# A change to a kernel

A Trainium2 kernel in raw Bass. Each change is traced through the code before it is run; then its result is given, and at the end why.

## The inputs

From the reference program:

~~~python
kernel_name = 'mk_decoder_preln_d1_seqx_r2_945b1c'
~~~

The reference program's inputs, by name, type and shape:

~~~text
x: float32 [4, 1024, 512]
ctx_1024: float32 [4, 64, 512]
mask_Bx1xSxS2_ik1: int32 [4, 1, 1024, 64]
L0_attn_W_qkv: float32 [512, 1536]
L0_attn_W_out: float32 [512, 512]
L0_attn_b_out: float32 [512]
L0_xattn_Wq: float32 [512, 512]
L0_xattn_bq: float32 [512]
L0_xattn_Wk: float32 [512, 512]
L0_xattn_bk: float32 [512]
L0_xattn_Wv: float32 [512, 512]
L0_xattn_bv: float32 [512]
L0_xattn_Wo: float32 [512, 512]
L0_ffn_w1: float32 [512, 2048]
L0_ffn_b1: float32 [2048]
L0_ffn_w2: float32 [2048, 512]
L0_ffn_b2: float32 [512]
~~~

## The kernel

This version passes the check below. Parts that the changes do not touch are left out, as marked.

~~~python
import concourse.bass as bass
from concourse import mybir
from contextlib import ExitStack
P = 128
BATCH, SEQ, E = 4, 1024, 512
EC = E // P
TILE = 512
NB = TILE // P
TILES = BATCH * SEQ // TILE
TILES_PER_BATCH = SEQ // TILE
KEYS = 64
HEADS, HEAD_DIM = 16, 32
PAIRS = HEADS // 2
# ... lines 14 to 22 left out
VALUE_BANK = (1, 2, 3, 4)
SCORE_BANK = (0, 1, 2, 3, 5, 6, 7, 0)
# ... lines 25 to 31 stand in the diff
    fp32, fp32r, i32 = mybir.dt.float32, mybir.dt.float32r, mybir.dt.int32
    ALU, ACT, AX = mybir.AluOpType, mybir.ActivationFunctionType, mybir.AxisListType
    def product(pe, out_ap, lhs, rhs, start, stop):
        pe.matmul(out_ap, lhs[1], rhs[0], start=start, stop=False)
        pe.matmul(out_ap, lhs[0], rhs[1], start=False, stop=False)
        return pe.matmul(out_ap, lhs[0], rhs[0], start=False, stop=stop)
    def f(ap):
        return ap.bitcast(fp32)
    def cols(n, width=P):
        return slice(n * width, (n + 1) * width)
    x_blocks = x.rearrange("b (n p) e -> (b n) p e", p=P)
    out_blocks = out.rearrange("b (n p) e -> (b n) p e", p=P)
    x2_dram = nc.dram_tensor("x2_dram", (TILES * NB, P, E), fp32).ap()
# ... lines 45 to 47 left out
    with whole:
        def names(stack):
            def sb(name, shape, dt=fp32):
                return stack.enter_context(nc.sbuf_tensor(name, shape, dt))
            def pair(name, shape):
                return sb(name + "_hi", shape, fp32r), sb(name + "_lo", shape, fp32r)
            def sem(name):
                return stack.enter_context(nc.semaphore(name))
            return sb, pair, sem
        def at(hl, *index):
            return tuple(part[(slice(None),) + index] for part in hl)
        sb, pair, sem = names(whole)
        bank = [whole.enter_context(nc.psum_tensor(f"bank{i}", [P, TILE], fp32)) for i in range(8)]
        ident = sb("ident", [P, P])
        resid = sb("resid", [P, 2, NB, E])
# ... lines 63 to 67 left out
        mv1, mv2, mv3 = sb("mv1", [P, NB, 2]), sb("mv2", [P, NB, 2]), sb("mv3", [P, NB, 2])
        ve1, ve2, ve3 = sb("ve1", [P, NB]), sb("ve2", [P, NB]), sb("ve3", [P, NB])
        rstd1, rstd2, rstd3 = sb("rstd1", [P, NB]), sb("rstd2", [P, NB]), sb("rstd3", [P, NB])
        minus_half = sb("minus_half", [P, NB])
        x_loaded = [sem(f"x_loaded{i}") for i in range(NB)]
        x2_stored = [sem(f"x2_stored{i}") for i in range(NB)]
        x2_loaded = [sem(f"x2_loaded{i}") for i in range(NB)]
        w1_loaded = [sem(f"w1_loaded{i}") for i in range(STAGES)]
        w2_loaded = [sem(f"w2_loaded{i}") for i in range(STAGES)]
        ln1, ln2, ln3 = (tuple(sem(f"{n}_{what}") for what in ("stats", "mv", "ve", "rstd", "ready"))
                         for n in ("ln1", "ln2", "ln3"))
        z1_ready, z2_ready, z3_ready = ln1[4], ln2[4], ln3[4]
        z1T_done, z1T_hi, z1T_lo = sem("z1T_done"), sem("z1T_hi"), sem("z1T_lo")
        z2T_done, z2T_hi, z2T_lo = sem("z2T_done"), sem("z2T_hi"), sem("z2T_lo")
        z3T_done, z3T_hi, z3T_lo = sem("z3T_done"), sem("z3T_hi"), sem("z3T_lo")
        filled = sem("filled")
        def chunks(ap):
            return ap.rearrange("p (c t) -> p c t", c=EC)
        def norm_stats(dve, rows_of, mv, ln, t):
            for i in range(NB):
                dve.bn_stats(stats[:, i, :], rows_of(i)).then_inc(ln[0], 1)
            dve.wait_ge(ln[0], NB * (t + 1))
            dve.nop(nofuse=True)
            for i in range(NB):
                dve.bn_aggr(mv[:, i, :], stats[:, i, :]).then_inc(ln[1], 1)
        def norm_rstd(pool, mv, ve, rstd, ln, t):
            pool.wait_ge(ln[1], NB * (t + 1))
            pool.nop(nofuse=True)
            pool.tensor_scalar(ve[:, :], mv[:, :, 1], LN_EPS, None, ALU.add).then_inc(ln[2], 1)
            pool.wait_ge(ln[2], t + 1)
            pool.tensor_tensor(rstd[:, :], ve[:, :], minus_half[:, :], ALU.pow).then_inc(ln[3], 1)
        def norm_rows(dve, rows_of, mv, rstd, ln, t):
            dve.wait_ge(ln[3], t + 1)
            for i in range(NB):
                dve.tensor_scalar(zn[:, i, :], rows_of(i), mv[:, i, 0:1], rstd[:, i:i + 1],
                                  ALU.subtract, ALU.mult).then_inc(ln[4], 1)
        def transposed_rows(pe, ready, t, i, to_bank, done):
            pe.wait_ge(ready, NB * t + i + 1)
            for c in range(EC):
                last = pe.transpose(bank[to_bank][:, cols(c)], zn[:, i, cols(c)], ident[:, :])
            last.then_inc(done, 1)
        def transpose_high(act, i, from_bank, done, made, t):
            act.wait_ge(done, NB * t + i + 1)
            act.activation(zT[0][:, :, cols(i)], chunks(bank[from_bank][:, :]), ACT.Copy).then_inc(made, 1)
        def transpose_low(dve, i, from_bank, hi_made, made, t):
            dve.wait_ge(hi_made, NB * t + i + 1)
            dve.tensor_tensor(zT[1][:, :, cols(i)], chunks(bank[from_bank][:, :]), f(zT[0][:, :, cols(i)]),
                              ALU.subtract).then_inc(made, 1)
        def load_ff_weights(sp, c):
            s = c % STAGES
            sp.dma_start(w1_raw[:, s, :, :], w1[:, cols(c)].rearrange("(c p) n -> p c n", p=P)
                         ).then_inc(w1_loaded[s], 16)
            sp.dma_start(w2_raw[:, s, :], w2[cols(c), :]).then_inc(w2_loaded[s], 16)
        def load_x2(sp, t, slot, i):
            sp.dma_start(resid[:, slot, i, :], x2_dram[t * NB + i, :, :]).then_inc(x2_loaded[i], 16)
        layer = ExitStack()
        with layer:
            sb, pair, sem = names(layer)
# ... lines 126 to 128 left out
            wo = pair("wo", [P, EC, E])
            x_in = sb("x_in", [P, NB, E])
            bq_col = sb("bq_col", [P, EC])
            bout_row = sb("bout_row", [P, E])
# ... lines 133 to 138 stand in the diff
            with setup:
                sb, pair, sem = names(setup)
                RAWS, PARTS = 2 * NB, 8
# ... lines 142 to 145 left out
                values = sb("values", [P, BATCH, E])
                bk_col = sb("bk_col", [P, EC])
                bv_row = sb("bv_row", [P, E])
                raw_loaded = [sem(f"raw_loaded{i}") for i in range(RAWS)]
                ctx_loaded, bias_loaded = sem("ctx_loaded"), sem("bias_loaded")
                split_hi, split_lo, split_lo_pool = sem("split_hi"), sem("split_lo"), sem("split_lo_pool")
                ctx_hi, ctx_lo = sem("ctx_hi"), sem("ctx_lo")
                shaped, part_used = sem("shaped"), sem("part_used")
# ... lines 154 to 160 stand in the diff
                for c in range(EC):
                    CHUNKS += [wqkvT[2 * E + c * P:2 * E + (c + 1) * P, :], woutT[cols(c), :]]
                CHUNKS += [w[cols(c), :] for w in (xwkT, xwvT, xwqT, xwoT) for c in range(EC)]
                FOLDED = 24
                TARGET = [at(part, n % PARTS) for n in range(FOLDED)]
                TARGET += [at(w, c) for w in (wq, wo) for c in range(EC)]
                with nc.Block() as block:
                    @block.sync
                    def _(sp):
# ... lines 170 to 182 left out
                        sp.wait_ge(keys_out, EC)
                        sp.dma_start(keys_dram.rearrange("b p n -> p b n"),
                                     keysT[:, :, :, :].rearrange("p b c k -> p b (c k)")).then_inc(kv_stored, 16)
# ... lines 186 to 192 stand in the diff
                            act.wait_ge(raw_loaded[n % RAWS], 16 * (n // RAWS + 1))
                            if PARTS <= n < FOLDED:
                                act.wait_ge(part_used, (n - PARTS) // 2 + 1)
                            act.activation(TARGET[n][0], raw(n), ACT.Copy).then_inc(split_hi, 1)
                        def evacuate_high(hl, banks, done, made):
                            act.wait_ge(done, 1)
                            for m in range(EC):
                                act.activation(hl[0][:, m, :], bank[banks + m][:, :], ACT.Copy).then_inc(made, 1)
# ... lines 201 to 215 left out
                        act.wait_ge(keys_done, 1)
                        for m in range(EC):
# ... lines 218 to 223 stand in the diff
                            dve.wait_ge(split_hi, n + 1)
                            dve.tensor_tensor(TARGET[n][1], raw(n), f(TARGET[n][0]), ALU.subtract
                                              ).then_inc(split_lo, 1)
                        def evacuate_low(hl, banks, hi, made):
                            for m in range(EC):
                                dve.wait_ge(hi, m + 1)
                                dve.tensor_tensor(hl[1][:, m, :], bank[banks + m][:, :], f(hl[0][:, m, :]),
# ... lines 231 to 243 left out
                        for i in range(NB):
                            dve.wait_ge(x_loaded[i], 16)
                        norm_stats(dve, lambda i: x_in[:, i, :], mv1, ln1, 0)
                        norm_rows(dve, lambda i: x_in[:, i, :], mv1, rstd1, ln1, 0)
                        dve.wait_ge(bias_loaded, 64)
                        dve.wait_ge(values_done, 1)
# ... lines 250 to 255 stand in the diff
                        pool.memset(causal[:, :], 0.0).then_inc(filled, 1)
                        pool.memset(minus_half[:, :], -0.5).then_inc(filled, 1)
# ... lines 258 to 260 left out
                        pool.affine_select(out=ident[:, :], in_=ident[:, :], compare_op=ALU.not_equal, fill=1.0,
                                           base=0, pattern=[[-1, P]], channel_multiplier=1).then_inc(shaped, 1)
                        pool.affine_select(out=causal[:, :], in_=causal[:, :], compare_op=ALU.is_ge, fill=MASKED,
                                           base=0, pattern=[[-1, P]], channel_multiplier=1).then_inc(shaped, 1)
                        norm_rstd(pool, mv1, ve1, rstd1, ln1, 0)
# ... lines 266 to 269 left out
                        pool.wait_ge(shaped, 2)
                        pool.wait_ge(split_lo_pool, len(CHUNKS) - FOLDED)
                    @block.tensor
                    def _(pe):
                        def fold(first_chunk, banks, done):
                            for c in range(EC):
                                n = first_chunk + 2 * c
                                pe.wait_ge(split_lo, n + 2)
                                for m in range(EC):
                                    last = product(pe, bank[banks + m][:, :], at(part, n % PARTS, cols(m)),
                                                   at(part, (n + 1) % PARTS), c == 0, c == EC - 1)
                                last.then_inc(part_used if c < EC - 1 else done, 1)
                                if c == EC - 1:
                                    pe.wait_ge(done, 1)
# ... lines 284 to 288 left out
                        for c in range(EC):
                            pe.wait_ge(split_lo, 16 + c + 1)
                            for m in range(EC):
                                last = product(pe, bank[m][:, 0:BATCH * KEYS], at(part, (16 + c) % PARTS, cols(m)),
                                               at(ctx2, c, slice(None), 0), c == 0, c == EC - 1)
                        last.then_inc(keys_done, 1)
                        pe.wait_ge(wvo_lo, EC)
                        for c in range(EC):
                            pe.wait_ge(split_lo, 20 + c + 1)
                            for b in range(BATCH):
# ... lines 299 to 304 stand in the diff
                yv = pair("yv", [P, EC, TILE])
                qo = pair("qo", [P, EC, TILE])
# ... lines 307 to 312 left out
                prob = sb("prob", [P, NB, P])
# ... lines 314 to 316 left out
                mask_loaded, mask_ready = sem("mask_loaded"), sem("mask_ready")
                y_done, s1_done, v_done, pT_done, pv_done = (
                    sem("y_done"), sem("s1_done"), sem("v_done"), sem("pT_done"), sem("pv_done"))
                q_done, s2_done, o_done, proj_done = sem("q_done"), sem("s2_done"), sem("o_done"), sem("proj_done")
                y_hi, v_hi, pT_hi, q_hi, o_hi = sem("y_hi"), sem("v_hi"), sem("pT_hi"), sem("q_hi"), sem("o_hi")
                y_lo, v_lo, pT_lo, q_lo, o_lo = sem("y_lo"), sem("v_lo"), sem("pT_lo"), sem("q_lo"), sem("o_lo")
                s1_masked, s1_max, s1_bias, s1_exp, s1_den, s1_rden, prob_ready = (
                    sem("s1_masked"), sem("s1_max"), sem("s1_bias"), sem("s1_exp"), sem("s1_den"),
                    sem("s1_rden"), sem("prob_ready"))
                s2_masked, attn_full, attn_lo = sem("s2_masked"), sem("attn_full"), sem("attn_lo")
                kv_loaded, kv_hi, kv_ready = sem("kv_loaded"), sem("kv_hi"), sem("kv_ready")
                x_biased, x1_ready, x2_ready = sem("x_biased"), sem("x1_ready"), sem("x2_ready")
# ... lines 329 to 338 left out
                def pipeline(engine, step):
                    step(0, None, 0)
                    step(1, 0, 1)
                    with engine.Fori(0, (TILES - 2) // 2) as n:
                        for u in range(2):
                            step(2 * n + u + 2, 2 * n + u + 1, u)
                    step(None, TILES - 1, 0)
                def first(t):
                    return isinstance(t, int) and t == 0
                with nc.Block() as block:
                    @block.sync
                    def _(sp):
# ... lines 351 to 354 left out
                        def load_kv(t):
                            batch = t // TILES_PER_BATCH
# ... lines 357 to 362 stand in the diff
                            for i in range(NB):
                                sp.wait_ge(x1_ready, NB * t + i + 1)
                                load_x(sp, t + 1, i)
                            sp.wait_ge(kv_ready, len(BLOCKS) * (t + 1))
# ... lines 367 to 377 stand in the diff
                            pool.wait_ge(attn_full, PAIRS * b + j + 1)
                            pool.tensor_tensor(attn[1][:, j % 4, :], act_in[:, j % 3, :], f(attn[0][:, j % 4, :]),
                                               ALU.subtract).then_inc(attn_lo, 1)
# ... lines 381 to 386 stand in the diff
                            if a is not None:
                                pool.wait_ge(z1_ready, NB * (a + 1))
                                for i in range(NB):
                                    pool.tensor_tensor(x_in[:, i, :], x_in[:, i, :], bout_row[:, :], ALU.add
                                                       ).then_inc(x_biased, 1)
                            if b is not None:
                                for j in range(4, 8):
# ... lines 394 to 401 stand in the diff
                        def y_high(a, m):
                            act.wait_ge(y_done, EC * a + m + 1)
                            act.activation(yv[0][:, m, :], bank[4 + m][:, :], ACT.Copy).then_inc(y_hi, 1)
                        def v_high(a, i):
                            act.wait_ge(v_done, NB * a + i + 1)
                            act.activation(yv[0][:, i, :], bank[VALUE_BANK[i]][:, :], ACT.Copy).then_inc(v_hi, 1)
                        def o_high(b, m):
                            act.wait_ge(o_done, EC * b + m + 1)
                            act.activation(qo[0][:, m, :], bank[OUT_BANK[m]][:, :], ACT.Copy).then_inc(o_hi, 1)
                        def silu(b, j):
                            act.wait_ge(s2_masked, PAIRS * b + j + 1)
                            act.activation(attn[0][:, j % 4, :], act_in[:, j % 3, :], ACT.Silu)
                            act.activation(act_in[:, j % 3, :], act_in[:, j % 3, :], ACT.Silu
                                           ).then_inc(attn_full, 1)
                        def step(a, b, par):
                            if b is not None:
# ... lines 418 to 420 left out
                                for m in range(EC):
# ... lines 422 to 428 stand in the diff
                                for j in range(4):
                                    silu(b, j)
                            if a is not None:
# ... lines 432 to 434 left out
                                for i in range(NB):
                                    act.activation(prob[:, i, :], prob[:, i, :], ACT.Exp, bias=nbias[:, i:i + 1],
                                                   scale=SELF_SCALE, accum_out=sums[:, i:i + 1]
                                                   ).then_inc(s1_exp, 1)
# ... lines 439 to 472 stand in the diff
                        def low(hl, m, from_bank, hi_made, made, value):
                            dve.wait_ge(hi_made, value)
                            dve.tensor_tensor(hl[1][:, m, :], bank[from_bank][:, :], f(hl[0][:, m, :]),
                                              ALU.subtract).then_inc(made, 1)
                        def v_low(a, i):
                            low(yv, i, VALUE_BANK[i], v_hi, v_lo, NB * a + i + 1)
                        def o_low(b, m):
                            low(qo, m, OUT_BANK[m], o_hi, o_lo, EC * b + m + 1)
                        def q_low(b, m):
                            dve.wait_ge(q_hi, EC * b + m + 1)
                            dve.scalar_tensor_tensor(qo[1][:, m, :], bank[m][:, :], bq_col[:, m:m + 1],
                                                     f(qo[0][:, m, :]), ALU.add, ALU.subtract).then_inc(q_lo, 1)
                        def mask_scores(b, j):
                            dve.wait_ge(s2_done, PAIRS * b + j + 1)
                            if j >= 3:
                                dve.wait_ge(attn_lo, PAIRS * b + j - 2)
                            dve.scalar_tensor_tensor(act_in[:, j % 3, :], bank[SCORE_BANK[j]][:, :], CROSS_SCALE,
                                                     mask_f[:, :], ALU.mult, ALU.mult).then_inc(s2_masked, 1)
                        def x1_rows(i, par):
                            return resid[:, par, i, :]
                        def step(a, b, par):
                            if a is not None and not first(a):
                                for i in range(NB):
# ... lines 496 to 501 stand in the diff
                                                  ).then_inc(mask_ready, 1)
# ... lines 503 to 506 left out
                                q_low(b, 1)
# ... lines 508 to 517 stand in the diff
                                dve.wait_ge(mask_ready, b + 1)
                                for j in range(4):
                                    mask_scores(b, j)
                            if a is not None:
# ... lines 522 to 524 left out
                                for i in range(NB):
                                    dve.tensor_tensor(prob[:, i, :], bank[0][:, cols(i)], causal[:, :], ALU.add
                                                      ).then_inc(s1_masked, 1)
                                dve.wait_ge(s1_masked, NB * (a + 1))
                                dve.reduce_max(nmax[:, :], prob[:, :, :], AX.X, negate=True).then_inc(s1_max, 1)
# ... lines 530 to 532 left out
                                v_low(a, 0)
                                v_low(a, 1)
# ... lines 535 to 539 left out
                                for i in range(NB):
                                    dve.tensor_scalar(prob[:, i, :], prob[:, i, :], rden[:, i:i + 1], None, ALU.mult
# ... lines 542 to 559 stand in the diff
                                    dve.wait_ge(pv_done, NB * a + i + 1)
                                    if b is not None and not first(b):
                                        dve.wait_ge(x2_stored[i], 16 * b)
                                    dve.tensor_tensor(x1_rows(i, par), bank[BLOCK_BANK[i]][:, :], x_in[:, i, :],
                                                      ALU.add).then_inc(x1_ready, 1)
                                dve.wait_ge(x1_ready, NB * (a + 1))
# ... lines 566 to 571 left out
                                dve.nop(nofuse=True)
                                for i in range(NB):
# ... lines 574 to 586 stand in the diff
                                                  resid[:, 1 - par, i, :], ALU.add).then_inc(x2_ready, 1)
                            if b is not None:
                                for i in range(3):
                                    second_residual(i)
                            if a is not None:
                                for i in range(NB):
# ... lines 593 to 605 stand in the diff
                            project(VALUE_BANK[i], lambda c: at(zT, c, cols(i)), lambda c: at(wvo, c), v_done)
                        def cross_scores(m):
                            rows = [cols(n, 2 * HEAD_DIM) for n in range(2)]
                            for hl_k, hl_q in ((1, 0), (0, 1), (0, 0)):
                                for n, r in enumerate(rows):
                                    last = pe.matmul(bank[SCORE_BANK[2 * m + n]][:, :], kb[hl_k][r, m, :],
                                                     qo[hl_q][r, m, :], start=(hl_k, hl_q) == (1, 0),
                                                     stop=(hl_k, hl_q) == (0, 0))
                                    if (hl_k, hl_q) == (0, 0):
                                        last.then_inc(s2_done, 1)
                        def cross_output(b, m):
                            pe.wait_ge(attn_lo, PAIRS * b + 2 * m + 2)
                            for n in range(2):
                                j = 2 * m + n
                                last = product(pe, bank[OUT_BANK[m]][:, :], at(vb, j), at(attn, j % 4),
# ... lines 621 to 628 stand in the diff
                                for m in range(EC):
# ... lines 630 to 636 stand in the diff
                                pe.wait_ge(kv_ready, len(BLOCKS) * (b + 1))
                                for m in range(2):
                                    pe.wait_ge(q_lo, EC * b + 2 * m + 2)
                                    cross_scores(m)
                            if a is not None:
# ... lines 642 to 661 stand in the diff
                                    pe.wait_ge(s1_masked, NB * (a + 1))
# ... lines 663 to 676 stand in the diff
                                    pe.wait_ge(s2_masked, PAIRS * (b + 1))
                                for i in range(NB):
                                    if i >= 2:
# ... lines 680 to 696 stand in the diff
                                for i in range(NB):
                                    transposed_rows(pe, z2_ready, a, i, BLOCK_BANK[i], z2T_done)
# ... lines 699 to 702 left out
        with feed:
            sb, pair, sem = names(feed)
# ... lines 705 to 710 left out
            out_stored = [sem(f"out_stored{i}") for i in range(NB)]
            b_loaded, x2_biased = sem("b_loaded"), sem("x2_biased")
            w1_hi, w1_lo, w2_hi, w2_lo = sem("w1_hi"), sem("w1_lo"), sem("w2_hi"), sem("w2_lo")
            up_done, hid_full, hid_lo, out_ready = sem("up_done"), sem("hid_full"), sem("hid_lo"), sem("out_ready")
            down_done, rows_done = sem("down_done"), sem("rows_done")
            DOWNS = FC - 1
            def feed_tiles(engine, step):
                step(0, True, 0)
                with engine.Fori(0, (TILES - 2) // 2) as n:
                    for u in range(2):
                        step(2 * n + u + 1, True, 1 - u)
                step(TILES - 1, False, 1)
            def splits_weights(t):
                return isinstance(t, int) and t == 0
            with nc.Block() as block:
                @block.sync
                def _(sp):
                    def step(t, more, par):
                        if splits_weights(t):
                            sp.dma_start(b1_col[:, :], b1).then_inc(b_loaded, 16)
# ... lines 731 to 741 stand in the diff
                                load_x2(sp, t + 1, 1 - par, i)
                        for i in range(NB):
                            sp.wait_ge(out_ready, NB * t + i + 1)
                            sp.dma_start(out_blocks[t * NB + i, :, :], resid[:, par, i, :]
                                         ).then_inc(out_stored[i], 16)
                    feed_tiles(sp, step)
                    for i in range(NB):
                        sp.wait_ge(out_stored[i], 16 * TILES)
                @block.gpsimd
# ... lines 751 to 756 stand in the diff
                    def split_w2(c):
                        s = c % STAGES
# ... lines 759 to 762 left out
                                           ).then_inc(w2_lo, 1)
                    def step(t, more, par):
# ... lines 765 to 775 stand in the diff
                    def split_w1(c):
                        act.wait_ge(w1_loaded[c % STAGES], 16 * (c // STAGES + 1))
                        act.activation(w1p[0][:, :, cols(c)], w1_raw[:, c % STAGES, :, :], ACT.Copy
                                       ).then_inc(w1_hi, 1)
                    def step(t, more, par):
                        for c in range(FC):
                            if splits_weights(t) and c + 2 < FC:
# ... lines 783 to 786 left out
                            act.activation(hid[0][:, c % 4, :], bank[4 + c % 3][:, :], ACT.Gelu,
# ... lines 788 to 790 left out
                            act.activation(gelu_out[:, c % 2, :], bank[4 + c % 3][:, :], ACT.Gelu,
# ... lines 792 to 800 left out
                def _(dve):
                    def split_w1(c):
                        dve.wait_ge(w1_hi, c + 1)
                        dve.tensor_tensor(w1p[1][:, :, cols(c)], w1_raw[:, c % STAGES, :, :],
                                          f(w1p[0][:, :, cols(c)]), ALU.subtract).then_inc(w1_lo, 1)
                    def step(t, more, par):
                        for c in range(FC):
                            if splits_weights(t) and c + 2 < FC:
                                split_w1(c + 2)
                            if c == 8 and more:
                                for i in range(NB):
                                    dve.wait_ge(x2_loaded[i], 16 * (t + 2))
                                dve.nop(nofuse=True)
                                norm_stats(dve, lambda i: resid[:, 1 - par, i, :], mv3, ln3, t + 1)
                            if c == 12 and more:
                                dve.wait_ge(z3T_done, NB * (t + 1))
# ... lines 817 to 823 left out
                        dve.wait_ge(x2_biased, NB * (t + 1))
# ... lines 825 to 832 left out
                def _(pe):
                    def up(t, c):
# ... lines 835 to 838 left out
                        for k in range(EC):
                            last = product(pe, bank[4 + c % 3][:, :], at(w1p, k, cols(c)), at(zT, k),
                                           k == 0, k == EC - 1)
                        last.then_inc(up_done, 1)
                    def down(t, c):
# ... lines 844 to 848 left out
                        for i in range(NB):
                            last = product(pe, bank[i][:, :], at(hid, c % 4, cols(i)), at(w2p, c),
                                           c == 0, c == FC - 1)
                            if c == FC - 1:
                                last.then_inc(rows_done, 1)
                        if c < FC - 1:
                            last.then_inc(down_done, 1)
                    def next_rows(t, i):
                        transposed_rows(pe, z3_ready, t + 1, i, LN3_BANK[i], z3T_done)
                    def step(t, more, par):
                        pe.wait_ge(z3T_lo, NB * (t + 1))
# ... lines 860 to 902 left out
~~~

## The check

Each version is built for the chip and then run in the instruction-level simulator with its race detector on. The run must end, and the outputs must be finite and agree with the reference within bounds. A version can fail by a data race, a semaphore race, a deadlock, NaN or inf, wrong values, a read of memory that it has not written, or a refusal by the build. The simulator fills memory that was never written with NaN and refuses most reads of bytes that still belong to an earlier tile.

## Change 1, to the kernel above

~~~diff
--- before.py
+++ after.py
@@ -25,7 +25,7 @@
 OUT_BANK = (3, 4, 5, 1)
 BLOCK_BANK = (6, 7, 0, 2)
 PROJ_BANK = (3, 4, 5, 1)
-FIRST_BANK = (2, 6, 7, 0)
+FIRST_BANK = (4, 5, 6, 7)
 LN3_BANK = (7, 5, 6, 4)
 def decoder_layer_program(nc, x, ctxT, mask, wqkvT, woutT, b_out, xwqT, bq, xwkT, bk, xwvT, bv, xwoT,
                           w1, b1, w2, b2, out):
@@ -133,6 +133,7 @@
             causal = sb("causal", [P, P])
             kb = pair("kb", [P, EC, P])
             vb = pair("vb", [P, PAIRS, P])
+            kv_stored = sem("kv_stored")
             def load_x(sp, t, i):
                 sp.dma_start(x_in[:, i, :], x_blocks[t * NB + i, :, :]).then_inc(x_loaded[i], 16)
             setup = ExitStack()
@@ -154,7 +155,7 @@
                 wqk_done, wvo_done, keys_done, values_done = (
                     sem("wqk_done"), sem("wvo_done"), sem("keys_done"), sem("values_done"))
                 wqk_hi, wqk_lo, wvo_hi, wvo_lo = sem("wqk_hi"), sem("wqk_lo"), sem("wvo_hi"), sem("wvo_lo")
-                keys_out, values_out, kv_stored = sem("keys_out"), sem("values_out"), sem("kv_stored")
+                keys_out, values_out = sem("keys_out"), sem("values_out")
                 def raw(n):
                     return resid[:, n % RAWS // NB, n % NB, :]
                 CHUNKS = [wqkvT[h * E + c * P:h * E + (c + 1) * P, :] for c in range(EC) for h in (0, 1)]
@@ -186,7 +187,6 @@
                         sp.wait_ge(values_out, BATCH)
                         sp.dma_start(values_dram.rearrange("b p n -> p b n"), values[:, :, :]
                                      ).then_inc(kv_stored, 16)
-                        sp.wait_ge(kv_stored, 32)
                     @block.scalar
                     def _(act):
                         def split_high(n):
@@ -218,6 +218,8 @@
                             act.activation(keysT[:, :, m, :], bank[m][:, 0:BATCH * KEYS].rearrange(
                                 "p (b k) -> p b k", b=BATCH), ACT.Identity, bias=bk_col[:, m:m + 1]
                                 ).then_inc(keys_out, 1)
+                        for i in range(NB):
+                            transpose_high(act, i, i, z1T_done, z1T_hi, 0)
                     @block.vector
                     def _(dve):
                         def split_low(n):
@@ -250,6 +252,8 @@
                         for b in range(BATCH):
                             dve.tensor_tensor(values[:, b, :], bank[4 + b][:, :], bv_row[:, :], ALU.add
                                               ).then_inc(values_out, 1)
+                        for i in range(NB):
+                            transpose_low(dve, i, i, z1T_hi, z1T_lo, 0)
                     @block.gpsimd
                     def _(pool):
                         pool.memset(ident[:, :], 0.0).then_inc(filled, 1)
@@ -299,6 +303,10 @@
                                 last = product(pe, bank[4 + b][:, :], at(ctx2, c, b), at(part, (20 + c) % PARTS),
                                                c == 0, c == EC - 1)
                         last.then_inc(values_done, 1)
+                        pe.wait_ge(shaped, 2)
+                        pe.wait_ge(keys_out, EC)
+                        for i in range(NB):
+                            transposed_rows(pe, z1_ready, 0, i, i, z1T_done)
             both = ExitStack()
             with both:
                 sb, pair, sem = names(both)
@@ -357,6 +365,7 @@
                             sp.dma_start(keys_now[:, :, :].rearrange("p c k -> p (c k)"), keys_dram[batch, :, :]
                                          ).then_inc(kv_loaded, 16)
                             sp.dma_start(values_now[:, :], values_dram[batch, :, :]).then_inc(kv_loaded, 16)
+                        sp.wait_ge(kv_stored, 32)
                         load_kv(0)
                         load_mask(0)
                         with sp.Fori(0, TILES - 1) as t:
@@ -367,11 +376,11 @@
                             load_kv(t + 1)
                             sp.wait_ge(mask_ready, t + 1)
                             load_mask(t + 1)
+                        for i in range(NB):
+                            sp.wait_ge(x1_ready, NB * (TILES - 1) + i + 1)
+                            sp.dma_start(x_in[:, i, :], x2_dram[i, :, :]).then_inc(x_loaded[i], 16)
                         for c in range(STAGES):
                             load_ff_weights(sp, c)
-                        for i in range(NB):
-                            sp.wait_ge(x2_stored[i], 16 * (TILES - 1))
-                            load_x2(sp, 0, 0, i)
                     @block.gpsimd
                     def _(pool):
                         def silu_low(b, j):
@@ -381,6 +390,8 @@
                         def step(a, b, par):
                             if a is not None and not first(a):
                                 norm_rstd(pool, mv1, ve1, rstd1, ln1, a)
+                            if a is None:
+                                norm_rstd(pool, mv3, ve3, rstd3, ln3, 0)
                             if b is not None:
                                 for j in range(4):
                                     silu_low(b, j)
@@ -394,8 +405,6 @@
                                     silu_low(b, j)
                             if a is not None:
                                 norm_rstd(pool, mv2, ve2, rstd2, ln2, a)
-                            else:
-                                norm_rstd(pool, mv3, ve3, rstd3, ln3, 0)
                         pipeline(pool, step)
                     @block.scalar
                     def _(act):
@@ -422,7 +431,7 @@
                                     act.wait_ge(q_done, EC * b + m + 1)
                                     act.activation(qo[0][:, m, :], bank[m][:, :], ACT.Identity,
                                                    bias=bq_col[:, m:m + 1]).then_inc(q_hi, 1)
-                            if a is not None:
+                            if a is not None and not first(a):
                                 for i in range(NB):
                                     transpose_high(act, i, 4 + i, z1T_done, z1T_hi, a)
                             if b is not None:
@@ -439,34 +448,34 @@
                                 v_high(a, 0)
                                 v_high(a, 1)
                             if b is not None:
+                                if a is None:
+                                    for i in range(NB):
+                                        transpose_high(act, i, FIRST_BANK[i], z3T_done, z3T_hi, 0)
                                 o_high(b, 0)
                                 o_high(b, 1)
-                                for j in range(4, 8):
-                                    silu(b, j)
-                            if a is not None:
-                                v_high(a, 2)
+                                silu(b, 4)
+                                silu(b, 5)
+                            if a is not None:
                                 act.wait_ge(pT_done, a + 1)
                                 act.activation(probT[0][:, :], bank[1][:, :], ACT.Copy).then_inc(pT_hi, 1)
+                            if b is not None:
+                                silu(b, 6)
+                                silu(b, 7)
+                            if a is not None:
+                                v_high(a, 2)
                                 v_high(a, 3)
-                            else:
-                                transpose_high(act, 0, FIRST_BANK[0], z3T_done, z3T_hi, 0)
                             if b is not None:
                                 o_high(b, 2)
-                                if a is None:
-                                    transpose_high(act, 1, FIRST_BANK[1], z3T_done, z3T_hi, 0)
                                 o_high(b, 3)
-                            for i in range(NB) if a is not None else (2, 3):
-                                if a is not None:
+                            if a is not None:
+                                for i in range(NB):
                                     transpose_high(act, i, BLOCK_BANK[i], z2T_done, z2T_hi, a)
-                                else:
-                                    transpose_high(act, i, FIRST_BANK[i], z3T_done, z3T_hi, 0)
                             if b is not None:
                                 for i in range(NB):
                                     act.wait_ge(x2_ready, NB * b + i + 1)
-                                    if a is None:
-                                        act.wait_ge(x2_loaded[i], 16)
                                     act.dma_start(x2_dram[b * NB + i, :, :], resid[:, 1 - par, i, :]
                                                   ).then_inc(x2_stored[i], 16)
+                        act.wait_ge(kv_stored, 32)
                         pipeline(act, step)
                     @block.vector
                     def _(dve):
@@ -496,6 +505,10 @@
                                     dve.wait_ge(x_loaded[i], 16 * (a + 1))
                                 dve.nop(nofuse=True)
                                 norm_stats(dve, lambda i: x_in[:, i, :], mv1, ln1, a)
+                            if a is None:
+                                for i in range(NB):
+                                    dve.wait_ge(x_loaded[i], 16 * (TILES + 1))
+                                norm_stats(dve, lambda i: x_in[:, i, :], mv3, ln3, 0)
                             if b is not None:
                                 dve.wait_ge(mask_loaded, 32 * (b + 1))
                                 dve.tensor_scalar(mask_f[:, :], mask_i[:, :], 0.0, None, ALU.not_equal
@@ -508,10 +521,13 @@
                             if a is not None and not first(a):
                                 dve.wait_ge(z2T_done, NB * a)
                                 norm_rows(dve, lambda i: x_in[:, i, :], mv1, rstd1, ln1, a)
+                            if a is None:
+                                dve.wait_ge(z2T_done, NB * TILES)
+                                norm_rows(dve, lambda i: x_in[:, i, :], mv3, rstd3, ln3, 0)
                             if b is not None:
                                 q_low(b, 2)
                                 q_low(b, 3)
-                            if a is not None:
+                            if a is not None and not first(a):
                                 for i in range(NB):
                                     transpose_low(dve, i, 4 + i, z1T_hi, z1T_lo, a)
                             if b is not None:
@@ -542,18 +558,20 @@
                                                       ).then_inc(prob_ready, 1)
                             else:
                                 for i in range(NB):
-                                    dve.wait_ge(x2_loaded[i], 16)
-                                norm_stats(dve, lambda i: resid[:, 0, i, :], mv3, ln3, 0)
+                                    transpose_low(dve, i, FIRST_BANK[i], z3T_hi, z3T_lo, 0)
                             if b is not None:
                                 o_low(b, 0)
                                 o_low(b, 1)
-                                for j in range(4, 8):
+                                for j in range(4, 7):
                                     mask_scores(b, j)
                             if a is not None:
-                                v_low(a, 2)
                                 dve.wait_ge(pT_hi, a + 1)
                                 dve.tensor_tensor(probT[1][:, :], bank[1][:, :], f(probT[0][:, :]), ALU.subtract
                                                   ).then_inc(pT_lo, 1)
+                            if b is not None:
+                                mask_scores(b, 7)
+                            if a is not None:
+                                v_low(a, 2)
                                 v_low(a, 3)
                                 dve.wait_ge(x_biased, NB * (a + 1))
                                 for i in range(NB):
@@ -574,13 +592,8 @@
                                     dve.bn_aggr(mv2[:, i, :], stats[:, i, :]).then_inc(ln2[1], 1)
                                 norm_rows(dve, lambda i: x1_rows(i, par), mv2, rstd2, ln2, a)
                             else:
-                                norm_rows(dve, lambda i: resid[:, 0, i, :], mv3, rstd3, ln3, 0)
-                                transpose_low(dve, 0, FIRST_BANK[0], z3T_hi, z3T_lo, 0)
                                 o_low(b, 2)
-                                transpose_low(dve, 1, FIRST_BANK[1], z3T_hi, z3T_lo, 0)
                                 o_low(b, 3)
-                                transpose_low(dve, 2, FIRST_BANK[2], z3T_hi, z3T_lo, 0)
-                                transpose_low(dve, 3, FIRST_BANK[3], z3T_hi, z3T_lo, 0)
                             def second_residual(i):
                                 dve.wait_ge(proj_done, NB * b + i + 1)
                                 dve.tensor_tensor(resid[:, 1 - par, i, :], bank[PROJ_BANK[i]][:, :],
@@ -593,13 +606,12 @@
                                     transpose_low(dve, i, BLOCK_BANK[i], z2T_hi, z2T_lo, a)
                             if b is not None:
                                 second_residual(3)
+                        dve.wait_ge(kv_stored, 32)
                         pipeline(dve, step)
                     @block.tensor
                     def _(pe):
-                        def project(to_bank, lhs, rhs, done, before_last=None):
+                        def project(to_bank, lhs, rhs, done):
                             for c in range(EC):
-                                if c == EC - 1 and before_last is not None:
-                                    pe.wait_ge(*before_last)
                                 last = product(pe, bank[to_bank][:, :], lhs(c), rhs(c), c == 0, c == EC - 1)
                             last.then_inc(done, 1)
                         def value_rows(i):
@@ -621,8 +633,12 @@
                                                n == 0, n == 1)
                             last.then_inc(o_done, 1)
                         def output_rows(b, i):
-                            project(PROJ_BANK[i], lambda c: at(qo, c, cols(i)), lambda c: at(wo, c), proj_done,
-                                    (o_lo, EC * (b + 1)) if i == 0 else None)
+                            for c in range(EC):
+                                if i == 0 and c > 0:
+                                    pe.wait_ge(o_lo, EC * b + c + 1)
+                                last = product(pe, bank[PROJ_BANK[i]][:, :], at(qo, c, cols(i)), at(wo, c),
+                                               c == 0, c == EC - 1)
+                            last.then_inc(proj_done, 1)
                         def step(a, b, par):
                             if b is not None:
                                 pe.wait_ge(z2T_lo, NB * (b + 1))
@@ -630,7 +646,7 @@
                                     if m == 1 and not first(b):
                                         pe.wait_ge(x2_ready, NB * b)
                                     project(m, lambda c: at(wq, c, cols(m)), lambda c: at(zT, c), q_done)
-                            if a is not None:
+                            if a is not None and not first(a):
                                 for i in range(NB):
                                     transposed_rows(pe, z1_ready, a, i, 4 + i, z1T_done)
                             if b is not None:
@@ -642,20 +658,23 @@
                                 pe.wait_ge(z1T_lo, NB * (a + 1))
                                 for m in range(EC):
                                     project(4 + m, lambda c: at(wqk, c, cols(m)), lambda c: at(zT, c), y_done)
+                                if b is not None:
+                                    pe.wait_ge(s2_masked, PAIRS * b + 4)
+                                value_rows(0)
                                 pe.wait_ge(y_lo, EC * (a + 1))
-                                if b is not None:
-                                    pe.wait_ge(s2_masked, PAIRS * b + 1)
                                 for i in range(NB):
                                     for c in range(EC):
                                         last = product(pe, bank[0][:, cols(i)], at(yv, c, cols(i)),
                                                        at(zT, c, cols(i)), c == 0, c == EC - 1)
                                 last.then_inc(s1_done, 1)
-                                if b is not None:
-                                    pe.wait_ge(s2_masked, PAIRS * b + 3)
-                                value_rows(0)
                                 value_rows(1)
-                            if b is not None:
+                            else:
+                                for i in range(NB):
+                                    transposed_rows(pe, z3_ready, 0, i, FIRST_BANK[i], z3T_done)
                                 pe.wait_ge(s2_masked, PAIRS * b + 4)
+                            if b is not None:
+                                if a is None:
+                                    pe.wait_ge(z3T_lo, NB)
                                 cross_output(b, 0)
                                 cross_output(b, 1)
                                 if a is not None:
@@ -663,14 +682,14 @@
                                 cross_scores(2)
                                 cross_scores(3)
                             if a is not None:
+                                pe.wait_ge(prob_ready, NB * (a + 1))
+                                pe.wait_ge(v_lo, NB * a + 2)
+                                for i in range(NB):
+                                    last = pe.transpose(bank[1][:, cols(i)], prob[:, i, :], ident[:, :])
+                                last.then_inc(pT_done, 1)
                                 if b is not None:
                                     pe.wait_ge(o_lo, EC * b + 2)
                                 value_rows(2)
-                                pe.wait_ge(prob_ready, NB * (a + 1))
-                                pe.wait_ge(v_lo, NB * a + 2)
-                                for i in range(NB):
-                                    last = pe.transpose(bank[1][:, cols(i)], prob[:, i, :], ident[:, :])
-                                last.then_inc(pT_done, 1)
                                 value_rows(3)
                                 pe.wait_ge(pT_lo, a + 1)
                                 if b is not None:
@@ -680,17 +699,9 @@
                                         pe.wait_ge(v_lo, NB * a + i + 1)
                                     product(pe, bank[BLOCK_BANK[i]][:, :], at(probT, cols(i)), at(yv, i), True, True
                                             ).then_inc(pv_done, 1)
-                            else:
-                                transposed_rows(pe, z3_ready, 0, 0, FIRST_BANK[0], z3T_done)
                             if b is not None:
                                 cross_output(b, 2)
-                                if a is None:
-                                    transposed_rows(pe, z3_ready, 0, 1, FIRST_BANK[1], z3T_done)
                                 cross_output(b, 3)
-                                if a is None:
-                                    transposed_rows(pe, z3_ready, 0, 2, FIRST_BANK[2], z3T_done)
-                                    transposed_rows(pe, z3_ready, 0, 3, FIRST_BANK[3], z3T_done)
-                                pe.wait_ge(o_lo, EC * b + 3)
                                 for i in range(3):
                                     output_rows(b, i)
                             if a is not None:
@@ -731,11 +742,15 @@
                             sp.dma_start(b2_row[:, :], b2.partition_broadcast(P)).then_inc(b_loaded, 16)
                             for i in range(NB):
                                 sp.wait_ge(x2_stored[i], 16 * TILES)
-                                load_x2(sp, 1, 1, i)
+                                load_x2(sp, 0, 0, i)
                             for c in range(STAGES, FC):
                                 sp.wait_ge(w1_lo, c - STAGES + 1)
                                 sp.wait_ge(w2_lo, c - STAGES + 1)
                                 load_ff_weights(sp, c)
+                                if c == 6:
+                                    sp.wait_ge(x2_biased, NB)
+                                    for i in range(NB):
+                                        load_x2(sp, 1, 1, i)
                         elif more:
                             for i in range(NB):
                                 sp.wait_ge(out_stored[i], 16 * t)
@@ -751,6 +766,9 @@
                 def _(pool):
                     def add_bias(t, slot):
                         pool.wait_ge(z3_ready, NB * (t + 1))
+                        if splits_weights(t):
+                            for i in range(NB):
+                                pool.wait_ge(x2_loaded[i], 16)
                         for i in range(NB):
                             pool.tensor_tensor(resid[:, slot, i, :], resid[:, slot, i, :], b2_row[:, :], ALU.add
                                                ).then_inc(x2_biased, 1)
@@ -765,11 +783,12 @@
                         if splits_weights(t):
                             for c in range(FC):
                                 split_w2(c)
+                                if c == 3:
+                                    add_bias(0, 0)
                         if more:
                             norm_rstd(pool, mv3, ve3, rstd3, ln3, t + 1)
                             add_bias(t + 1, 1 - par)
                     pool.wait_ge(b_loaded, 32)
-                    add_bias(0, 0)
                     feed_tiles(pool, step)
                 @block.scalar
                 def _(act):
~~~

### Trace

1. Hunks in order.
- FIRST_BANK (2,6,7,0) → (4,5,6,7).
- `kv_stored` moves from the setup stack to the layer stack.
- Setup sync drops `sp.wait_ge(kv_stored, 32)`.
- Setup scalar, vector and tensor gain tile 0's z1 transpose: banks 0..3, `zT`, z1T semaphores.
- Second block, sync: a kv_stored wait; after the loop, x2 tile 0 goes to `x_in` on `x_loaded`; load_x2(0) leaves.
- gpsimd: LN3's rstd moves to the top of the last step.
- scalar: new order of v_high, pT, silu and o_high; z3 highs move up; kv_stored wait.
- vector: mv3 from `x_in`, new order, kv_stored wait.
- tensor: value_rows(0) before the s1 scores, pT before value_rows(2), z3 transposes early, o_lo waits per chunk.
- Feed: load_x2(0,0) first, load_x2(1,1) at c == 6, `add_bias(0, 0)` after split_w2(3).

2. Setup transposes. Do banks 0..3 still hold keys? `pe.wait_ge(keys_out, EC)` waits for all four scalar evacuations. `shaped` 2 covers `ident`, and z1_ready comes from setup's norm_rows. Scalar writes `zT[0]` after z1T_done i+1; vector subtracts after z1T_hi i+1. `zT` and `zn` also serve the feed section, so they outlive setup. Vector's transpose_low follows its values adds, and PE does not wait on it in setup: no cycle. The counts reach 4, which step(0, None, 0) meets with `pe.wait_ge(z1T_lo, NB * (a + 1))`; `not first(a)` skips the second copy. Tile 1 then waits for 5..8. Values banks 4..7 were read before z1T_lo, so y may overwrite them.

3. Lifetime of keysT and values. Can a new tensor of `both` land on bytes still read by the store DMAs? Scalar and vector each wait `kv_stored, 32` before pipeline; sync waits before load_kv(0). PE writes PSUM only. Pool's first printed write into `both` is `attn[1]`, after attn_full from scalar, so it is ordered too; its other writes go to `x_in` and the ve/rstd buffers of outer stacks. The semaphore lives in layer, with two increments of 16 and every wait at 32, so partial counts cannot satisfy one. Closed.

4. Normal step on PE, banks in order. q in 0..3; z1T and then y in 4..7; scores 0..3 in 0..3. `s2_masked, PAIRS * b + 4` frees 0..3. v0→1, s1→0 after y_lo, v1→2, out0→3, out1→4 (y consumed). After s1_masked, scores 4..7 →5,6,7,0. pT→1 after v_lo +2. v2→3 and v3→4 after o_lo +2. pv→6,7,0,2 after s2_masked 8(b+1) and v_lo +2. out2→5, out3→1 after pT_lo. Each overwrite follows a wait for the reader.

5. v0 is now made before s1 reads `yv`. Could v_high(a, 0) overwrite y while s1 reads it? v_done no longer implies s1. Scalar reaches v_high only after the Exp instructions, which use prob and nbias, products of s1_done, s1_masked and s1_max on vector. Lines 432 to 434, with the exact wait, are left out, but they are outside the diff. Scalar is strict FIFO by the Trainium skill's ScalarE/VectorE queue statement (PSUM page), so v_high follows.

6. Deadlock test for a=1, b=0. Vector does o_low 0,1 and masks 4,5,6, then waits pT_hi. Scalar needs silu 4,5 (s2_masked 5,6: given), then pT_done. PE issues scores 4..7 before waiting prob_ready, which vector signalled before o_low. So pT runs. Mask 6 needs attn_lo 4; mask 7 needs attn_lo 5, from silu(4), which precedes pT_hi. Silu 6,7 follow masks 6,7; v_high 2,3 then find v_done, since PE needs only o_lo +2 for them. PE then gets pT_lo, s2_masked 8 and v_lo 3,4. No cycle. Silu(4) overwrites attn slot 0 only after o_high 0,1, hence after both cross outputs.

7. output_rows. The wait for o_lo +3 is gone, and c=0 of i=0 has no wait. With a present, PE has already waited o_lo +2; bank 3 held v2, covered by v_lo +3. With a None, does anything order chunk 0 of `qo` and bank 3? cross_output(3) waits attn_lo 8b+8, which needs masks 4..7, issued on vector after o_low(0) and o_low(1). Vector is FIFO, and its in-order execution makes the mask's increment follow them. c=1,2,3 wait o_lo +2,+3,+4, covering bank 4 and bank 5 for i=1,2, and out3's bank 1 for the later i=3.

8. Last step, LN3 through `x_in`. sync waits x1_ready 28+i+1, then reads `x2_dram[i]` with no x2_stored wait of its own. Is that store done? Vector, before x1 of a=7 with b=6, waits `x2_stored[i], 16 * b` = 96. Tile 6's store is issued only after x2_ready of that step, later on vector, so 96 means tiles 0..5 landed fully. x1_ready carries that to sync. `x_in[i]`'s last readers, the bias add and the x1 add, precede it. x_loaded has 8 tile loads plus one: 144 = 16*(TILES+1). Closed.

9. LN3 continues: vector's stats increment ln3, pool's moved norm_rstd runs at the top, and norm_rows waits z2T_done 32 before replacing `zn`. PE does q and scores 0..3 first, so z3T_done implies the reads of `zT` by q ended before scalar rewrites it. z3T uses 4..7: proj 4,5 freed by x2_ready 28, block 6,7 by z2T_lo 32. Scalar does silu 0..3, then z3 highs; vector does masks 0..3, then lows; PE waits z3T_lo 4 before cross_output(0). Masks 0..3 do not need z3. No cycle. `zT` then stays for feed, which waits z3T_lo 4.

10. Feed. load_x2(0, 0) waits x2_stored 128, so both resid slots are free of store reads. pool waits z3_ready 4 and x2_loaded 16, adds bias, and gives x2_biased 4. At c == 6 sync waits that before load_x2(1,1), so the second increment cannot mix with the first wait. Vector's c=8 needs x2_loaded 32. Could sync stall? split_w2(0..3) uses chunks loaded before c=6, and add_bias uses a load issued before the loop, plus b_loaded 32 and z3_ready; none needs chunk 7 or later. STAGES is among left-out lines; c == 6 needs STAGES ≤ 6, and nothing printed contradicts it. Final rows wait x2_biased 4(t+1). For t=1 add_bias gets t=1, then register values, so `splits_weights` adds no second wait.

11. Operands: no new pool access to PSUM, transposes are fp32 with `ident`, subtractions have one PSUM input. No added SBUF tensor. The riskiest new access is the x2_dram[i] read without its own wait; `dve.wait_ge(x2_stored[i], 16 * b)` closes it. Second is c=0 of output_rows in the last step, closed by attn_lo through vector's order. No fault was found; the forecast is a pass, with the unseen lines as the remaining risk.

Verdict before the run: it passes the check (chance of passing: 82 in 100).

### Result

The version passed the check.

## Why change 1 passed

A near version failed with a data race:

~~~text
RaceCondition: Single-core race (core 0)
WRITE(prob) without proper synchronization with prior op READ(values) that updates kv_stored to 32, but this WRITE only waited on kv_stored >= 0. The prior op is SDMA packets on HWDGE queue of SP (qSPDynamicHW) engines 0,1,2,3,4,5,6,7,8,9,10,11,12,13,14,15 (#42 on engine 0).
Prior Instruction I-120 :  SP DMACopy wait:S[values_out]>=4 out=[dt.float32@values_dram_set:[[512, 128], [65536, 4], [1, 512]]] in=[dt.float32@values_set:[[2048, 128], [512, 4], [1, 512]]] queue=qSPDynamicHW mode=Copy oob_is_err=True cce_op=AluOpType.bypass single_packet=False ant_dge_precooked=True  update:S[kv_stored]+=16
[cut]
~~~

From that version to this one:

~~~diff
--- before.py
+++ after.py
@@ -476,4 +476,5 @@
                                     act.dma_start(x2_dram[b * NB + i, :, :], resid[:, 1 - par, i, :]
                                                   ).then_inc(x2_stored[i], 16)
+                        act.wait_ge(kv_stored, 32)
                         pipeline(act, step)
                     @block.vector
@@ -606,4 +607,5 @@
                             if b is not None:
                                 second_residual(3)
+                        dve.wait_ge(kv_stored, 32)
                         pipeline(dve, step)
                     @block.tensor
~~~

The most fragile place is the hand-over from the setup stack to `both`. Before the change `sp.wait_ge(kv_stored, 32)` stood inside the setup block. Now that block can end while the stores of `keysT` and `values` still read SBUF, and tensors of `both` can take those bytes.

The near version lacked only `act.wait_ge(kv_stored, 32)` and `dve.wait_ge(kv_stored, 32)` before `pipeline`. Its message names the pair: `WRITE(prob)` against `READ(values)` by the store I-120, with the write having waited only on `kv_stored >= 0`. The shown part does not name the writing engine. The first printed write of `prob` is the vector's masked-score add, so it is likely that one; scalar's `Exp` writes it later. Sync's own wait held back only sync's loads.

With both waits, scalar and vector start `pipeline` after two full increments of 16. Tensor writes PSUM only, and pool's first printed write into `both`, `attn[1]`, follows `attn_full` from scalar.

The deciding rule, that an engine's write to reused bytes must be ordered after the earlier DMA that reads them, here by its completion semaphore `kv_stored`, comes from the message. The Trainium skill agrees: only the full count means a DMA has finished (DMA page). The simulator's pass settles nothing about the chip.

The trace in hindsight. The forecast was right. Step 3 decided it: it asked whether new tensors of `both` could land on bytes the store DMAs still read, and closed that with the scalar, vector and sync waits on `kv_stored`; the near version's message confirms that hazard. Step 5 leaned on vector and scalar lines left out, and step 10 on the unprinted value of STAGES. The pass settles for the simulator the `x2_dram` read in step 8, the bare c = 0 of `output_rows` in step 7, and the feed order at `c == 6`.

To carry over. When a wait on a DMA that reads a freed tensor is moved out of the block that frees it, check every engine that first writes the reused bytes for its own wait, or a chain of waits, reaching that DMA's full count.
